# A change to a kernel

A Trainium2 kernel in raw Bass. Each change is traced through the code before it is run; then its result is given, and at the end why.

## The inputs

From the reference program:

~~~python
kernel_name = 'mk_conv_seq_d1_conv_nhwc96_fe286c'
_drawn_inputs = setup_inputs
def setup_inputs(seed: int = 0):
    np.random.seed(seed)
    _w = jnp.asarray
    def _rec_inputs():
        import jax
        import jax.numpy as jnp
        _gk = jax.random.key(seed)
        x = -9.26e-05 + 0.9999 * jax.random.normal(jax.random.fold_in(_gk, 1), (8, 512, 96, 96), jnp.float32)
        return x
    x = _rec_inputs()
    def _L0_conv_setup():
        import jax, jax.numpy as jnp
        import numpy as np
        B, C, H, W = (8, 512, 96, 96)
        CQ = C // 8
        NEG = jnp.float32(1e+30)
        ks = jax.random.split(jax.random.key(seed), 8)
        s = 0.05
        return {'x': jax.random.normal(ks[0], (B, C, H, W), jnp.float32), 'Wq': jax.random.normal(ks[1], (CQ, C), jnp.float32) * s, 'bq': jnp.zeros((CQ,), jnp.float32), 'Wk': jax.random.normal(ks[2], (CQ, C), jnp.float32) * s, 'bk': jnp.zeros((CQ,), jnp.float32), 'Wv': jax.random.normal(ks[3], (C, C), jnp.float32) * s, 'bv': jnp.zeros((C,), jnp.float32), 'gamma': jnp.full((1,), 0.1, jnp.float32)}
    _L0_conv_all = _L0_conv_setup()
    _L0_conv_in = {k: v for k, v in _L0_conv_all.items() if k in ('Wq', 'bq', 'Wk', 'bk', 'Wv', 'bv', 'gamma', )}
    del _L0_conv_all
    return {
        "x": x,
        "L0_conv_Wq": _L0_conv_in["Wq"],
        "L0_conv_bq": _L0_conv_in["bq"],
        "L0_conv_Wk": _L0_conv_in["Wk"],
        "L0_conv_bk": _L0_conv_in["bk"],
        "L0_conv_Wv": _L0_conv_in["Wv"],
        "L0_conv_bv": _L0_conv_in["bv"],
        "L0_conv_gamma": _L0_conv_in["gamma"],
    }
def setup_inputs(seed=0):
    import zlib
    import numpy as np
    out = dict(_drawn_inputs(seed))
    spreads = {'L0_conv_bq': (0.0, 0.321), 'L0_conv_bk': (0.0, 0.8), 'L0_conv_bv': (0.0, 0.8)}
    factors = {}
    for name, (base, spread) in spreads.items():
        noise = np.random.default_rng([zlib.crc32(name.encode()), seed]).standard_normal(out[name].shape)
        drawn = base * np.exp(spread * noise) if base else spread * noise
        out[name] = jnp.asarray(drawn.astype(out[name].dtype))
    for name, factor in factors.items():
        out[name] = (out[name] * factor).astype(out[name].dtype)
    return out
~~~

## The kernel

This version passes the check below.

~~~python
from contextlib import ExitStack
import concourse.bass as bass
from concourse import mybir
ALU = mybir.AluOpType
ACT = mybir.ActivationFunctionType
AX_X = mybir.AxisListType.X
F32 = mybir.dt.float32
F32R = mybir.dt.float32r
P = 128
N = 96
POS = N * N
ROWS = 4
CP = ROWS * N
CHUNKS = N // ROWS
ERING = 4
PRING = 3
PIECE = 2
PIECES = N // PIECE
CRING = 6
RRING = 3
CBANKS = 4
RBANKS = 3
A_FIRST, A_LAST = 6, 17
B_FIRST, B_LAST = 18, 22
B_EACH = 5
def a_chunks(n):
    return [2 * (n - A_FIRST), 2 * (n - A_FIRST) + 1] if A_FIRST <= n <= A_LAST else []
def b_groups(n):
    first = (n - B_FIRST) * B_EACH
    return list(range(first, min(first + B_EACH, CHUNKS))) if B_FIRST <= n <= B_LAST else []
def out_slot(n):
    return n % (CHUNKS - 1)
def criss_cross_attention(nc, x, x_col, x_row, wqk_t, wv_t, bqk, bv, gamma, out):
    B = x.shape[0]
    C = wv_t.shape[0]
    CT = C // P
    CQ = wqk_t.shape[1] // 2
    assert x.shape[1] == CHUNKS and x.shape[2] == P and x.shape[3] == CT * CP and 2 * CQ == P
    HALVES = 2
    halves = [slice(h * CT // HALVES, (h + 1) * CT // HALVES) for h in range(HALVES)]
    SLOT = CT * CP
    e_dram = nc.dram_tensor("e_scratch", (2, B, N, N, N), F32, kind="Internal").ap()
    ctx = ExitStack()
    with ctx:
        def sb(name, shape, dt=F32, at=None):
            return (at or ctx).enter_context(nc.sbuf_tensor(name, shape, dt))
        def sem(name):
            return ctx.enter_context(nc.semaphore(name))
        with ExitStack() as s1:
            XA = sb("XA", [P, 2, CT, CP], F32, s1)
            Sx = sb("Sx", [P, 2, CT, CP], F32R, s1)
            E = sb("E", [P, ERING, ROWS, N], F32, s1)
            KQ = sb("KQ", [P, POS], F32, s1)
            Kg = sb("Kg", [P, 2, CP], F32, s1)
            st = sb("st", [P, 4, N], F32, s1)
        with ExitStack() as s2:
            sb("below_raw", [P, 16, CT, CP], F32, s2)
            raw_v = sb("raw_v", [P, CT, C], F32, s2)
            raw_qk = sb("raw_qk", [P, CT, P], F32, s2)
        Y = sb("Y", [P, CHUNKS + 1, CT, CP])
        SX_SLOTS, E_SLOT, KQ_SLOT, KG_SLOT = (2, 3), 4, 5, 11
        Wv_hi = sb("Wv_hi", [P, CT, C], F32R)
        Wv_lo = sb("Wv_lo", [P, CT, C], F32R)
        Wqk_hi = sb("Wqk_hi", [P, CT, P], F32R)
        Wqk_lo = sb("Wqk_lo", [P, CT, P], F32R)
        XT_r = sb("XT_r", [P, RRING, PIECE, C])
        with ExitStack() as s3:
            XT_c = sb("XT_c", [P, CRING - RRING, PIECE, C], F32, s3)
        Sy = sb("Sy", [P, 2, CT, CP], F32R)
        Pe = sb("Pe", [N, PRING, ROWS, N])
        Pt = sb("Pt", [P, 2, CP])
        Q = sb("Q", [P, 2, CP])
        mx = sb("mx", [N, 2, N])
        zs = sb("zs", [N, 2, N])
        F = sb("F", [N, 2, N])
        ident = sb("ident", [N, N])
        bqk_sb = sb("bqk_sb", [P, 1])
        gamma_sb = sb("gamma_sb", [P, 1])
        bv_sb = sb("bv_sb", [P, CT])
        bank = [ctx.enter_context(nc.psum_tensor(f"bank{i}", [P, 512], F32)) for i in range(8)]
        oc_ps, or_ps, proj_ps = (*bank[0:3], bank[5]), bank[0:RBANKS], bank[3:5]
        ec_ps, t_ps = bank[5:7], bank[7]
        st_ps, f_ps = bank[5], bank[6]
        def qk_ps(a, m):
            return bank[3] if a == 0 and m % 2 else bank[5]
        def er_ps(a, m):
            return bank[4] if a == 0 and m % 2 else bank[6]
        def turns(a):
            return 2 if a == 0 else 1
        def column_piece(i):
            j = i % CRING
            return XT_r[:, j, :, :] if j < RRING else XT_c[:, j - RRING, :, :]
        wqk_in, wv_in, small_in = sem("wqk_in"), sem("wv_in"), sem("small_in")
        w_hi_made, w_lo_made, gbv_made = sem("w_hi_made"), sem("w_lo_made"), sem("gbv_made")
        ident_made, zeros_made = sem("ident_made"), sem("zeros_made")
        xt_zeroed, kg_zeroed = sem("xt_zeroed"), sem("kg_zeroed")
        xa_in = [sem(f"xa_in{j}") for j in range(2)]
        x_hi_made, x_lo_made, x_half_used = sem("x_hi_made"), sem("x_lo_made"), sem("x_half_used")
        qk_summed, kq_evicted = sem("qk_summed"), sem("kq_evicted")
        q_gathered, k_gathered = sem("q_gathered"), sem("k_gathered")
        e_summed, e_maxed, e_shifted = sem("e_summed"), sem("e_maxed"), sem("e_shifted")
        e_exped, c_masked, z_summed = sem("e_exped"), sem("c_masked"), sem("z_summed")
        e_stored = [sem(f"e_stored{j}") for j in range(ERING)]
        st_turned, st_step, st_exped = sem("st_turned"), sem("st_step"), sem("st_exped")
        f_turned, f_made = sem("f_turned"), sem("f_made")
        p_in = [sem(f"p_in{j}") for j in range(PRING)]
        p_scaled, p_turned, pt_made = sem("p_scaled"), sem("p_turned"), sem("pt_made")
        xtc_in = [sem(f"xtc_in{j}") for j in range(CRING)]
        xtr_in = [sem(f"xtr_in{j}") for j in range(RRING)]
        o_summed = sem("o_summed")
        c_moved_dve, c_moved_act, r_added = sem("c_moved_dve"), sem("c_moved_act"), sem("r_added")
        y_hi_made, y_lo_made = sem("y_hi_made"), sem("y_lo_made")
        proj_summed, out_made = sem("proj_summed"), sem("out_made")
        xres_in = [sem(f"xres_in{j}") for j in range(2)]
        out_stored = [sem(f"out_stored{j}") for j in range(2)]
        by_dma = (*xa_in, *e_stored, *p_in, *xtc_in, *xtr_in, *xres_in, *out_stored)
        by_pe = (x_half_used, qk_summed, e_summed, p_turned, o_summed, proj_summed)
        by_act = (x_hi_made, kq_evicted, q_gathered, e_exped, pt_made, c_moved_act, y_hi_made)
        by_dve = (x_lo_made, e_maxed, e_shifted, z_summed, c_moved_dve, r_added, y_lo_made, out_made, f_made)
        by_pool = (k_gathered, c_masked, p_scaled)
        START = {**{s: 16 for s in by_dma}, **{s: 8 for s in (*by_pe, *by_act, *by_dve, *by_pool)}}
        def past(s, n):
            return n + START[s]
        def e_no(a, i):
            return a * (2 * CHUNKS) + i + 1
        def p_no(b, i):
            return b * (2 * CHUNKS) + i + 1
        def o_no(b, i):
            return b * (2 * N) + i + 1
        def out_landed(eng, b, n):
            eng.wait_ge(out_stored[n % 2], past(out_stored[n % 2], 16 * (b * (CHUNKS // 2) + n // 2 + 1)))
        def e_landed(eng, a, i):
            eng.wait_ge(e_stored[i % ERING], past(e_stored[i % ERING], 16 * (a * (2 * CHUNKS // ERING) + i // ERING + 1)))
        def batches(eng, prologue, whole, last):
            prologue()
            for b in range(B - 1):
                whole(b)
            last(B - 1)
        block = ctx.enter_context(nc.Block())
        @block.sync
        def _(sp):
            for s in by_dma:
                sp.sem_inc(s, START[s])
            def load_xa(a, m, before=True):
                j = m % 2
                if m >= 2:
                    sp.wait_ge(x_lo_made, past(x_lo_made, (a * CHUNKS + m - 1) * HALVES))
                elif before:
                    out_landed(sp, a - 1, m)
                sp.dma_start(XA[:, j, :, :].rearrange("p t n -> p (t n)"), x[a, m, :, :]).then_inc(xa_in[j], 16)
            def store_row_energies(a, m):
                sp.wait_ge(e_exped, past(e_exped, e_no(a, m)))
                sp.dma_start(e_dram[1, a, :, m * ROWS:(m + 1) * ROWS, :], E[0:N, m % ERING, :, :])\
                    .then_inc(e_stored[m % ERING], 16)
            def store_column_energies(a, g):
                sp.wait_ge(c_masked, past(c_masked, a * CHUNKS + g + 1))
                sp.dma_start(e_dram[0, a, :, g * ROWS:(g + 1) * ROWS, :], E[0:N, g % ERING, :, :])\
                    .then_inc(e_stored[g % ERING], 16)
            def load_p(b, i):
                along, n = i // CHUNKS, i % CHUNKS
                sp.wait_ge(p_turned, past(p_turned, p_no(b, i - PRING)))
                e_landed(sp, b, n if along else CHUNKS + n)
                sp.dma_start(Pe[:, i % PRING, :, :], e_dram[along, b, :, n * ROWS:(n + 1) * ROWS, :])\
                    .then_inc(p_in[i % PRING], 16)
            def load_xtc(b, i):
                if i < RRING:
                    sp.wait_ge(o_summed, past(o_summed, o_no(b, -1)))
                elif i < CRING:
                    sp.wait_ge(proj_summed, past(proj_summed, b * (CHUNKS * CT)))
                else:
                    sp.wait_ge(o_summed, past(o_summed, o_no(b, (i - CRING) * PIECE + PIECE - 1)))
                sp.dma_start(column_piece(i)[0:N, :, :], x_col[b, :, i * PIECE:(i + 1) * PIECE, :])\
                    .then_inc(xtc_in[i % CRING], 16)
            def load_xtr(b, i):
                if i < RRING:
                    sp.wait_ge(o_summed, past(o_summed, o_no(b, (PIECES - CRING + i) * PIECE + PIECE - 1)))
                else:
                    sp.wait_ge(o_summed, past(o_summed, o_no(b, N + (i - RRING) * PIECE + PIECE - 1)))
                sp.dma_start(XT_r[0:N, i % RRING, :, :], x_row[b, :, i * PIECE:(i + 1) * PIECE, :])\
                    .then_inc(xtr_in[i % RRING], 16)
            def load_xres(b, n):
                if n in (0, CHUNKS - 1):
                    sp.wait_ge(x_lo_made, past(x_lo_made, min(b + (1 if n == 0 else 2), B) * CHUNKS * HALVES))
                    out_landed(sp, b - 1 if n == 0 else b, CHUNKS - 1 if n == 0 else 0)
                else:
                    sp.wait_ge(y_lo_made, past(y_lo_made, (b * CHUNKS + n) * HALVES))
                sp.dma_start(Y[:, out_slot(n), :, :].rearrange("p t n -> p (t n)"), x[b, n, :, :])\
                    .then_inc(xres_in[n % 2], 16)
            def store_out(b, n):
                sp.wait_ge(out_made, past(out_made, (b * CHUNKS + n + 1) * CT))
                sp.dma_start(out[b, n, :, :], Y[:, out_slot(n), :, :].rearrange("p t n -> p (t n)"))\
                    .then_inc(out_stored[n % 2], 16)
            def first_loads(b):
                for i in range(RRING):
                    load_xtc(b, i)
                for i in range(PRING):
                    load_p(b, i)
            def column_stage(b):
                for i in range(RRING, CRING):
                    load_xtc(b, i)
                load_xres(b, 0)
                for g in range(CHUNKS):
                    load_p(b, g + PRING)
                    for i in (2 * g + CRING, 2 * g + CRING + 1):
                        if i < PIECES:
                            load_xtc(b, i)
                        elif i < PIECES + RRING:
                            load_xtr(b, i - PIECES)
            def row_stage(b, more):
                load_p(b, CHUNKS + 3)
                load_xtr(b, 3)
                load_xtr(b, 4)
                load_p(b, CHUNKS + 4)
                load_xtr(b, 5)
                for n in range(CHUNKS):
                    a_now = a_chunks(n) if more else []
                    b_now = b_groups(n) if more else []
                    if n + 1 < CHUNKS:
                        load_xres(b, n + 1)
                    if more and n + 1 == A_FIRST:
                        load_xa(b + 1, 0)
                        load_xa(b + 1, 1)
                    if a_now and a_now[0]:
                        store_row_energies(b + 1, a_now[0] - 1)
                    if a_now and a_now[0] + 2 < CHUNKS:
                        load_xa(b + 1, a_now[0] + 2)
                    if 2 * n + 6 < PIECES:
                        load_xtr(b, 2 * n + 6)
                    if n + 5 < CHUNKS:
                        load_p(b, CHUNKS + n + 5)
                    if more and n == CHUNKS - 2:
                        first_loads(b + 1)
                    if a_now:
                        store_row_energies(b + 1, a_now[0])
                        if a_now[1] + 2 < CHUNKS:
                            load_xa(b + 1, a_now[1] + 2)
                    if b_now and b_now[0] == 0:
                        store_row_energies(b + 1, CHUNKS - 1)
                    for g in b_now[:3]:
                        store_column_energies(b + 1, g)
                    store_out(b, n)
                    if 2 * n + 7 < PIECES:
                        load_xtr(b, 2 * n + 7)
                    for g in b_now[3:]:
                        store_column_energies(b + 1, g)
            def prologue():
                sp.dma_start(raw_qk[:, :, :], wqk_t.rearrange("(t p) n -> p t n", p=P)).then_inc(wqk_in, 16)
                load_xa(0, 0, before=False)
                sp.dma_start(bqk_sb[:, :], bqk).then_inc(small_in, 16)
                sp.dma_start(gamma_sb[:, :], gamma.to_broadcast((P, 1))).then_inc(small_in, 16)
                sp.dma_start(bv_sb[:, :], bv).then_inc(small_in, 16)
                load_xa(0, 1, before=False)
                sp.dma_start(raw_v[:, :, :], wv_t.rearrange("(t p) n -> p t n", p=P)).then_inc(wv_in, 16)
                for m in range(CHUNKS):
                    if m + 2 < CHUNKS:
                        load_xa(0, m + 2)
                    if m:
                        store_row_energies(0, m - 1)
                store_row_energies(0, CHUNKS - 1)
                for g in range(CHUNKS):
                    store_column_energies(0, g)
                    if g == CHUNKS // 2:
                        first_loads(0)
            def whole(b):
                column_stage(b)
                row_stage(b, True)
            def last(b):
                column_stage(b)
                row_stage(b, False)
            batches(sp, prologue, whole, last)
            for j in range(2):
                sp.wait_ge(out_stored[j], past(out_stored[j], 16 * (CHUNKS // 2) * B))
        @block.gpsimd
        def _(pool):
            for s in by_pool:
                pool.sem_inc(s, START[s])
            def gather_k(a, g):
                if g == 0:
                    pool.wait_ge(kq_evicted, past(kq_evicted, (a + 1) * CHUNKS))
                    pool.wait_ge(kg_zeroed, a + 1)
                pool.wait_ge(e_summed, past(e_summed, e_no(a, CHUNKS + g - 2)))
                src = KQ[0:CQ, :].rearrange("p (h w) -> p w h", w=N)[:, g * ROWS:(g + 1) * ROWS, :]
                nc.gpsimd.tensor_copy(Kg[0:CQ, g % 2, :].rearrange("p (w h) -> p w h", w=ROWS), src)\
                    .then_inc(k_gathered, 1)
            def zero_kg(a, before=True):
                if before:
                    out_landed(pool, a - 1, KG_SLOT)
                    pool.wait_ge(p_scaled, past(p_scaled, p_no(a - 1, CHUNKS + B_FIRST + 3)))
                nc.gpsimd.memset(Kg[CQ:P, :, :], 0.0).then_inc(kg_zeroed, 1)
                pool.wait_ge(kg_zeroed, a + 1)
            def mask(a, g):
                pool.wait_ge(e_exped, past(e_exped, e_no(a, CHUNKS + g)))
                at = E[0:N, g % ERING, :, :]
                nc.gpsimd.affine_select(out=at, in_=at, compare_op=ALU.not_equal, fill=0.0, base=0,
                                        pattern=[[0, ROWS], [-1, N]], channel_multiplier=1).then_inc(c_masked, 1)
            def scale(b, i):
                along, n = i // CHUNKS, i % CHUNKS
                if n == 0:
                    pool.wait_ge(f_made, past(f_made, b * 2 + along + 1))
                pool.wait_ge(p_in[i % PRING], past(p_in[i % PRING], 16 * (b * (2 * CHUNKS // PRING) + i // PRING + 1)))
                f = F[:, along, n * ROWS:(n + 1) * ROWS].unsqueeze(2).to_broadcast((N, ROWS, N))
                nc.gpsimd.tensor_tensor(Pe[:, i % PRING, :, :], Pe[:, i % PRING, :, :], f, ALU.mult)\
                    .then_inc(p_scaled, 1)
            def zero_xt(b):
                pool.wait_ge(proj_summed, past(proj_summed, b * (CHUNKS * CT)))
                nc.gpsimd.memset(XT_c[N:P, :, :, :], 0.0).then_inc(xt_zeroed, 1)
            def column_stage(b):
                for i in range(PRING):
                    scale(b, i)
                zero_xt(b)
                for g in range(CHUNKS):
                    scale(b, g + PRING)
            def row_stage(b, more):
                scale(b, CHUNKS + 3)
                for n in range(CHUNKS):
                    b_now = b_groups(n) if more else []
                    if b_now and b_now[0] == 0:
                        zero_kg(b + 1)
                        gather_k(b + 1, 0)
                        gather_k(b + 1, 1)
                    for g in b_now[:3]:
                        if g + 2 < CHUNKS:
                            gather_k(b + 1, g + 2)
                        mask(b + 1, g)
                    if n + 4 < CHUNKS:
                        scale(b, CHUNKS + n + 4)
                    for g in b_now[3:]:
                        if g + 2 < CHUNKS:
                            gather_k(b + 1, g + 2)
                        mask(b + 1, g)
            def prologue():
                nc.gpsimd.memset(ident[:, :], 0.0).then_inc(ident_made, 1)
                pool.wait_ge(ident_made, 1)
                nc.gpsimd.affine_select(out=ident[:, :], in_=ident[:, :], compare_op=ALU.not_equal, fill=1.0,
                                        base=0, pattern=[[-1, N]], channel_multiplier=1).then_inc(ident_made, 1)
                pool.wait_ge(ident_made, 2)
                nc.gpsimd.memset(Q[CQ:P, :, :], 0.0).then_inc(zeros_made, 1)
                pool.wait_ge(zeros_made, 1)
                nc.gpsimd.memset(Pt[N:P, :, :], 0.0).then_inc(zeros_made, 1)
                nc.gpsimd.memset(XT_r[N:P, :, :, :], 0.0).then_inc(zeros_made, 1)
                pool.wait_ge(zeros_made, 3)
                zero_kg(0, before=False)
                gather_k(0, 0)
                gather_k(0, 1)
                for g in range(CHUNKS):
                    if g + 2 < CHUNKS:
                        gather_k(0, g + 2)
                    mask(0, g)
            def whole(b):
                column_stage(b)
                row_stage(b, True)
            def last(b):
                column_stage(b)
                row_stage(b, False)
            batches(pool, prologue, whole, last)
        @block.scalar
        def _(act):
            for s in by_act:
                act.sem_inc(s, START[s])
            def round_x(a, m, before=True):
                j = m % 2
                act.wait_ge(xa_in[j], past(xa_in[j], 16 * (a * (CHUNKS // 2) + m // 2 + 1)))
                if m == 0 and before:
                    for slot in SX_SLOTS:
                        out_landed(act, a - 1, slot)
                for h, cts in enumerate(halves):
                    if h == 0:
                        act.wait_ge(x_half_used, past(x_half_used, a * CHUNKS + m))
                    else:
                        act.wait_ge(qk_summed, past(qk_summed, a * CHUNKS + m))
                    nc.scalar.activation(Sx[:, 0, cts, :], XA[:, j, cts, :], ACT.Copy).then_inc(x_hi_made, 1)
            def evict_kq(a, m, before=True):
                ps = qk_ps(a, m)
                act.wait_ge(qk_summed, past(qk_summed, a * CHUNKS + m + 1))
                act.wait_ge(e_summed, past(e_summed, e_no(a, m - 2)))
                if m % 4 == 0 and before:
                    out_landed(act, a - 1, KQ_SLOT + m // 4)
                nc.scalar.activation(KQ[:, m * CP:(m + 1) * CP], ps[:, 0:CP], ACT.Identity, bias=bqk_sb[:, :])
                nc.scalar.activation(Q[0:CQ, m % 2, :], ps[CQ:P, 0:CP], ACT.Identity, bias=bqk_sb[CQ:P, :])\
                    .then_inc(kq_evicted, 1)
            def exponentials(a, i):
                act.wait_ge(e_shifted, past(e_shifted, e_no(a, i)))
                at = E[0:N, i % ERING, :, :]
                nc.scalar.activation(at, at, ACT.Exp).then_inc(e_exped, 1)
            def gather_q(a, g):
                if g == 0:
                    act.wait_ge(kq_evicted, past(kq_evicted, (a + 1) * CHUNKS))
                act.wait_ge(e_summed, past(e_summed, e_no(a, CHUNKS + g - 2)))
                src = KQ[CQ:P, :].rearrange("p (h w) -> p w h", w=N)[:, g * ROWS:(g + 1) * ROWS, :]
                nc.scalar.activation(Q[0:CQ, g % 2, :].rearrange("p (w h) -> p w h", w=ROWS), src, ACT.Copy)\
                    .then_inc(q_gathered, 1)
            def copy_turned(b, i):
                act.wait_ge(p_turned, past(p_turned, p_no(b, i)))
                act.wait_ge(o_summed, past(o_summed, o_no(b, (i - 2) * ROWS + ROWS - 1)))
                nc.scalar.activation(Pt[0:N, i % 2, :], t_ps[0:N, 0:CP], ACT.Copy).then_inc(pt_made, 1)
            def move_column(b, i):
                act.wait_ge(o_summed, past(o_summed, o_no(b, i)))
                to = Y[:, 1:, :, :].rearrange("p n t (r w) -> p t n r w", w=N)[:, :, :, :, i]
                for t in range(CT):
                    last = nc.scalar.activation(
                        to[:, t, :, :], oc_ps[i % CBANKS][:, t * N:(t + 1) * N].rearrange("p (n r) -> p n r", r=ROWS),
                        ACT.Copy)
                last.then_inc(c_moved_act, 1)
            def round_y(b, n):
                act.wait_ge(r_added, past(r_added, b * N + (n + 1) * ROWS))
                act.wait_ge(proj_summed, past(proj_summed, (b * CHUNKS + n) * CT))
                if n == 0:
                    act.wait_ge(o_summed, past(o_summed, o_no(b, N - 1)))
                for cts in halves:
                    nc.scalar.activation(Sy[:, 0, cts, :], Y[:, n + 1, cts, :], ACT.Copy).then_inc(y_hi_made, 1)
            def factors(a):
                act.wait_ge(st_step, a * 8 + 3)
                nc.scalar.activation(st[0:N, 1:3, :], st[0:N, 1:3, :], ACT.Exp).then_inc(st_exped, 1)
            def column_stage(b):
                copy_turned(b, 0)
                for j in range(2):
                    out_landed(act, b - 1, CHUNKS - 3 + j)
                act.wait_ge(y_lo_made, past(y_lo_made, b * CHUNKS * HALVES))
                for i in range(ERING):
                    e_landed(act, b, 2 * CHUNKS - ERING + i)
                act.wait_ge(f_made, past(f_made, b * 2 + 2))
                for g in range(CHUNKS):
                    copy_turned(b, g + 1)
                    move_column(b, g * ROWS + 1)
                    move_column(b, g * ROWS + 3)
            def row_stage(b, more):
                copy_turned(b, CHUNKS + 1)
                round_y(b, 0)
                copy_turned(b, CHUNKS + 2)
                for n in range(CHUNKS):
                    a_now = a_chunks(n) if more else []
                    b_now = b_groups(n) if more else []
                    if a_now:
                        evict_kq(b + 1, a_now[0])
                        round_x(b + 1, a_now[1])
                        exponentials(b + 1, a_now[0])
                        evict_kq(b + 1, a_now[1])
                    if more and n + 1 == A_FIRST:
                        round_x(b + 1, 0)
                    if a_now and a_now[1] + 1 < CHUNKS:
                        round_x(b + 1, a_now[1] + 1)
                    if b_now and b_now[0] == 0:
                        gather_q(b + 1, 0)
                        gather_q(b + 1, 1)
                    for g in b_now[:3]:
                        if g + 2 < CHUNKS:
                            gather_q(b + 1, g + 2)
                        exponentials(b + 1, CHUNKS + g)
                    if n + 1 < CHUNKS:
                        round_y(b, n + 1)
                    if n + 3 < CHUNKS:
                        copy_turned(b, CHUNKS + n + 3)
                    if a_now:
                        exponentials(b + 1, a_now[1])
                    for g in b_now[3:]:
                        if g + 2 < CHUNKS:
                            gather_q(b + 1, g + 2)
                        exponentials(b + 1, CHUNKS + g)
                if more:
                    factors(b + 1)
            def prologue():
                act.wait_ge(wqk_in, 16)
                nc.scalar.activation(Wqk_hi[:, :, :], raw_qk[:, :, :], ACT.Copy).then_inc(w_hi_made, 1)
                round_x(0, 0, before=False)
                act.wait_ge(small_in, 48)
                for m in range(CHUNKS):
                    if m + 1 < CHUNKS:
                        round_x(0, m + 1)
                    evict_kq(0, m, before=False)
                    if m:
                        exponentials(0, m - 1)
                exponentials(0, CHUNKS - 1)
                gather_q(0, 0)
                gather_q(0, 1)
                for g in range(CHUNKS):
                    if g + 2 < CHUNKS:
                        gather_q(0, g + 2)
                    exponentials(0, CHUNKS + g)
                factors(0)
            def whole(b):
                column_stage(b)
                row_stage(b, True)
            def last(b):
                column_stage(b)
                row_stage(b, False)
            batches(act, prologue, whole, last)
        @block.vector
        def _(dve):
            for s in by_dve:
                dve.sem_inc(s, START[s])
            def low_x(a, m):
                for h, cts in enumerate(halves):
                    dve.wait_ge(x_hi_made, past(x_hi_made, (a * CHUNKS + m) * HALVES + h + 1))
                    nc.vector.tensor_tensor(Sx[:, 1, cts, :], XA[:, m % 2, cts, :], Sx[:, 0, cts, :].bitcast(F32),
                                            ALU.subtract).then_inc(x_lo_made, 1)
            def low_y(b, n, h):
                dve.wait_ge(y_hi_made, past(y_hi_made, (b * CHUNKS + n) * HALVES + h + 1))
                nc.vector.tensor_tensor(Sy[:, 1, halves[h], :], Y[:, n + 1, halves[h], :],
                                        Sy[:, 0, halves[h], :].bitcast(F32), ALU.subtract).then_inc(y_lo_made, 1)
            def shift(a, i, before=True):
                along, n = 1 - i // CHUNKS, i % CHUNKS
                src = er_ps(a, n) if along else ec_ps[n % 2]
                ps = src[0:N, 0:CP].rearrange("p (r n) -> p r n", r=ROWS)
                m = mx[:, along, n * ROWS:(n + 1) * ROWS]
                dve.wait_ge(e_summed, past(e_summed, e_no(a, i)))
                nc.vector.tensor_reduce(m, ps, AX_X, ALU.max).then_inc(e_maxed, 1)
                if i == 0 and before:
                    out_landed(dve, a - 1, E_SLOT)
                e_landed(dve, a, i - ERING)
                dve.wait_ge(e_maxed, past(e_maxed, e_no(a, i)))
                nc.vector.tensor_tensor(E[0:N, i % ERING, :, :], ps, m.unsqueeze(2).to_broadcast((N, ROWS, N)),
                                        ALU.subtract).then_inc(e_shifted, 1)
            def sum_z(a, i):
                along, n = 1 - i // CHUNKS, i % CHUNKS
                if along:
                    dve.wait_ge(e_exped, past(e_exped, e_no(a, i)))
                else:
                    dve.wait_ge(c_masked, past(c_masked, a * CHUNKS + n + 1))
                nc.vector.tensor_reduce(zs[:, along, n * ROWS:(n + 1) * ROWS], E[0:N, i % ERING, :, :], AX_X, ALU.add)\
                    .then_inc(z_summed, 1)
            def factors(a, before=True):
                turned = st_ps[0:N, 0:2 * N].rearrange("p (k n) -> p k n", k=2)
                dve.wait_ge(st_turned, a + 1)
                if before:
                    out_landed(dve, a - 1, KG_SLOT)
                nc.vector.tensor_tensor(st[0:N, 0, :], turned[:, 0, :], mx[:, 0, :], ALU.max).then_inc(st_step, 1)
                dve.wait_ge(st_step, a * 8 + 1)
                nc.vector.tensor_tensor(st[0:N, 1, :], mx[:, 0, :], st[0:N, 0, :], ALU.subtract).then_inc(st_step, 1)
                nc.vector.tensor_tensor(st[0:N, 2, :], turned[:, 0, :], st[0:N, 0, :], ALU.subtract)\
                    .then_inc(st_step, 1)
            def factors_of_columns(a):
                turned = st_ps[0:N, 0:2 * N].rearrange("p (k n) -> p k n", k=2)
                steps = a * 8
                dve.wait_ge(z_summed, past(z_summed, e_no(a, 2 * CHUNKS - 1)))
                dve.wait_ge(st_exped, a + 1)
                nc.vector.tensor_tensor(st[0:N, 3, :], turned[:, 1, :], st[0:N, 2, :], ALU.mult).then_inc(st_step, 1)
                nc.vector.tensor_tensor(st[0:N, 0, :], st[0:N, 1, :], zs[:, 0, :], ALU.mult).then_inc(st_step, 1)
                dve.wait_ge(st_step, steps + 5)
                nc.vector.tensor_tensor(st[0:N, 0, :], st[0:N, 0, :], st[0:N, 3, :], ALU.add).then_inc(st_step, 1)
                nc.vector.tensor_scalar(st[0:N, 1:3, :], st[0:N, 1:3, :], gamma_sb[0:N, 0:1], None, ALU.mult)\
                    .then_inc(st_step, 1)
                dve.wait_ge(st_step, steps + 7)
                nc.vector.reciprocal(st[0:N, 3, :], st[0:N, 0, :]).then_inc(st_step, 1)
                dve.wait_ge(st_step, steps + 8)
                dve.wait_ge(p_scaled, past(p_scaled, p_no(a, -1)))
                nc.vector.tensor_tensor(F[:, 0, :], st[0:N, 1, :], st[0:N, 3, :], ALU.mult).then_inc(f_made, 1)
                nc.vector.tensor_tensor(st[0:N, 0, :], st[0:N, 2, :], st[0:N, 3, :], ALU.mult).then_inc(f_turned, 1)
            def factors_of_rows(a):
                dve.wait_ge(f_turned, a * 2 + 2)
                nc.vector.tensor_copy(F[:, 1, :], f_ps[0:N, 0:N]).then_inc(f_made, 1)
            def move_column(b, i):
                dve.wait_ge(o_summed, past(o_summed, o_no(b, i)))
                to = Y[:, 1:, :, :].rearrange("p n t (r w) -> p t n r w", w=N)[:, :, :, :, i]
                for t in range(CT):
                    last = nc.vector.tensor_copy(
                        to[:, t, :, :], oc_ps[i % CBANKS][:, t * N:(t + 1) * N].rearrange("p (n r) -> p n r", r=ROWS))
                last.then_inc(c_moved_dve, 1)
            def add_row(b, n, r):
                i = n * ROWS + r
                dve.wait_ge(o_summed, past(o_summed, o_no(b, N + i)))
                at = Y[:, n + 1, :, r * N:(r + 1) * N]
                nc.vector.tensor_tensor(at, or_ps[i % RBANKS][:, 0:CT * N].rearrange("p (t n) -> p t n", t=CT), at,
                                        ALU.add).then_inc(r_added, 1)
            def finish(b, n, c):
                dve.wait_ge(proj_summed, past(proj_summed, (b * CHUNKS + n) * CT + c + 1))
                if c == 0:
                    j = n % 2
                    dve.wait_ge(xres_in[j], past(xres_in[j], 16 * (b * (CHUNKS // 2) + n // 2 + 1)))
                at = Y[:, out_slot(n), c, :]
                nc.vector.scalar_tensor_tensor(at, proj_ps[c % 2][:, 0:CP], bv_sb[:, c:c + 1], at,
                                               op0=ALU.add, op1=ALU.add).then_inc(out_made, 1)
            def column_stage(b):
                for j in range(2):
                    out_landed(dve, b - 1, CHUNKS - 3 + j)
                for i in range(ERING):
                    e_landed(dve, b, 2 * CHUNKS - ERING + i)
                for g in range(CHUNKS):
                    move_column(b, g * ROWS)
                    move_column(b, g * ROWS + 2)
            def row_stage(b, more):
                dve.wait_ge(c_moved_act, past(c_moved_act, (b + 1) * (N // 2)))
                for r in range(ROWS):
                    add_row(b, 0, r)
                add_row(b, 1, 0)
                low_y(b, 0, 0)
                add_row(b, 1, 1)
                low_y(b, 0, 1)
                add_row(b, 1, 2)
                add_row(b, 1, 3)
                for n in range(CHUNKS):
                    a_now = a_chunks(n) if more else []
                    b_now = b_groups(n) if more else []
                    turn_now = more and n == CHUNKS - 1
                    finish(b, n, 0)
                    if b_now and b_now[0]:
                        sum_z(b + 1, CHUNKS + b_now[0] - 1)
                    if a_now:
                        low_x(b + 1, a_now[1])
                        shift(b + 1, a_now[0])
                    if b_now:
                        shift(b + 1, CHUNKS + b_now[0])
                    if turn_now:
                        sum_z(b + 1, 2 * CHUNKS - 1)
                        factors(b + 1)
                    finish(b, n, 1)
                    if b_now:
                        shift(b + 1, CHUNKS + b_now[1])
                        sum_z(b + 1, CHUNKS + b_now[0])
                    if turn_now:
                        factors_of_columns(b + 1)
                    if a_now:
                        sum_z(b + 1, a_now[0])
                    finish(b, n, 2)
                    if a_now:
                        if a_now[1] + 1 < CHUNKS:
                            low_x(b + 1, a_now[1] + 1)
                        shift(b + 1, a_now[1])
                    if more and n + 1 == A_FIRST:
                        low_x(b + 1, 0)
                    if b_now:
                        shift(b + 1, CHUNKS + b_now[2])
                        sum_z(b + 1, CHUNKS + b_now[1])
                    if turn_now:
                        factors_of_rows(b + 1)
                    finish(b, n, 3)
                    if n + 1 < CHUNKS:
                        low_y(b, n + 1, 0)
                    if n + 2 < CHUNKS:
                        add_row(b, n + 2, 0)
                    if n + 1 < CHUNKS:
                        low_y(b, n + 1, 1)
                    if n + 2 < CHUNKS:
                        add_row(b, n + 2, 1)
                    if b_now:
                        shift(b + 1, CHUNKS + b_now[3])
                        sum_z(b + 1, CHUNKS + b_now[2])
                    if n + 2 < CHUNKS:
                        add_row(b, n + 2, 2)
                        add_row(b, n + 2, 3)
                    if a_now:
                        sum_z(b + 1, a_now[1])
                    for g in b_now[4:]:
                        shift(b + 1, CHUNKS + g)
                        sum_z(b + 1, CHUNKS + g - 1)
            def prologue():
                dve.wait_ge(w_hi_made, 1)
                nc.vector.tensor_tensor(Wqk_lo[:, :, :], raw_qk[:, :, :], Wqk_hi[:, :, :].bitcast(F32),
                                        ALU.subtract).then_inc(w_lo_made, 1)
                low_x(0, 0)
                dve.wait_ge(wv_in, 16)
                nc.vector.tensor_copy(Wv_hi[:, :, :], raw_v[:, :, :]).then_inc(w_hi_made, 1)
                dve.wait_ge(w_hi_made, 2)
                nc.vector.tensor_tensor(Wv_lo[:, :, :], raw_v[:, :, :], Wv_hi[:, :, :].bitcast(F32), ALU.subtract)\
                    .then_inc(w_lo_made, 1)
                dve.wait_ge(small_in, 48)
                nc.vector.tensor_scalar(bv_sb[:, :], bv_sb[:, :], gamma_sb[:, 0:1], None, ALU.mult)\
                    .then_inc(gbv_made, 1)
                dve.wait_ge(gbv_made, 1)
                for m in range(CHUNKS):
                    if m + 1 < CHUNKS:
                        low_x(0, m + 1)
                    shift(0, m, before=False)
                    if m:
                        sum_z(0, m - 1)
                sum_z(0, CHUNKS - 1)
                for g in range(CHUNKS):
                    shift(0, CHUNKS + g)
                    if g:
                        sum_z(0, CHUNKS + g - 1)
                sum_z(0, 2 * CHUNKS - 1)
                factors(0, before=False)
                factors_of_columns(0)
                factors_of_rows(0)
            def whole(b):
                column_stage(b)
                row_stage(b, True)
            def last(b):
                column_stage(b)
                row_stage(b, False)
            batches(dve, prologue, whole, last)
        @block.tensor
        def _(pe):
            for s in by_pe:
                pe.sem_inc(s, START[s])
            def project_kq(a, m):
                ps = qk_ps(a, m)
                pe.wait_ge(kq_evicted, past(kq_evicted, a * CHUNKS + m + 1 - turns(a)))
                if m == 0:
                    pe.wait_ge(f_made, past(f_made, a * 2))
                for ct in range(CT):
                    if ct % (CT // HALVES) == 0:
                        pe.wait_ge(x_lo_made, past(x_lo_made, (a * CHUNKS + m) * HALVES + ct // (CT // HALVES) + 1))
                    for n, (w, lo) in enumerate(((Wqk_hi, 0), (Wqk_hi, 1), (Wqk_lo, 0))):
                        last = nc.tensor.matmul(ps[:, 0:CP], w[:, ct, :], Sx[:, lo, ct, :],
                                                start=(ct == 0 and n == 0), stop=(ct == CT - 1 and n == 2))
                    if ct == CT // HALVES - 1:
                        last.then_inc(x_half_used, 1)
                last.then_inc(qk_summed, 1)
            def row_energies(a, m):
                pe.wait_ge(kq_evicted, past(kq_evicted, a * CHUNKS + m + 1))
                pe.wait_ge(e_shifted, past(e_shifted, e_no(a, m - turns(a))))
                for r in range(ROWS):
                    last = nc.tensor.matmul(er_ps(a, m)[0:N, r * N:(r + 1) * N], Q[:, m % 2, r * N:(r + 1) * N],
                                            KQ[:, m * CP + r * N:m * CP + (r + 1) * N], start=True, stop=True)
                last.then_inc(e_summed, 1)
            def column_energies(a, g):
                pe.wait_ge(q_gathered, past(q_gathered, a * CHUNKS + g + 1))
                pe.wait_ge(k_gathered, past(k_gathered, a * CHUNKS + g + 1))
                pe.wait_ge(e_shifted, past(e_shifted, e_no(a, CHUNKS + g - 2)))
                for r in range(ROWS):
                    last = nc.tensor.matmul(ec_ps[g % 2][0:N, r * N:(r + 1) * N], Q[:, g % 2, r * N:(r + 1) * N],
                                            Kg[:, g % 2, r * N:(r + 1) * N], start=True, stop=True)
                last.then_inc(e_summed, 1)
            def turn_stats(a):
                pe.wait_ge(z_summed, past(z_summed, e_no(a, CHUNKS - 1)))
                pe.wait_ge(e_shifted, past(e_shifted, e_no(a, 2 * CHUNKS - 1)))
                nc.tensor.transpose(st_ps[0:N, 0:N], mx[:, 1, :], ident[:, :])
                nc.tensor.transpose(st_ps[0:N, N:2 * N], zs[:, 1, :], ident[:, :]).then_inc(st_turned, 1)
            def turn_factors(a):
                pe.wait_ge(f_turned, a * 2 + 1)
                nc.tensor.transpose(f_ps[0:N, 0:N], st[0:N, 0, :], ident[:, :]).then_inc(f_turned, 1)
            def turn(b, i):
                pe.wait_ge(p_scaled, past(p_scaled, p_no(b, i)))
                pe.wait_ge(pt_made, past(pt_made, p_no(b, i - 1)))
                for r in range(ROWS):
                    last = nc.tensor.transpose(t_ps[0:N, r * N:(r + 1) * N], Pe[:, i % PRING, r, :], ident[:, :])
                last.then_inc(p_turned, 1)
            def attend_column(b, g, r):
                i = g * ROWS + r
                j, u = i // PIECE, i % PIECE
                if r == 0:
                    pe.wait_ge(pt_made, past(pt_made, p_no(b, g)))
                if u == 0:
                    pe.wait_ge(xtc_in[j % CRING],
                               past(xtc_in[j % CRING], 16 * (b * (PIECES // CRING) + j // CRING + 1)))
                moved = c_moved_act if r % 2 else c_moved_dve
                pe.wait_ge(moved, past(moved, b * (N // 2) + (i - CBANKS) // 2 + 1))
                for ct in range(CT):
                    last = nc.tensor.matmul(oc_ps[i % CBANKS][:, ct * N:(ct + 1) * N],
                                            column_piece(j)[:, u, ct * P:(ct + 1) * P], Pt[:, g % 2, r * N:(r + 1) * N],
                                            start=True, stop=True)
                last.then_inc(o_summed, 1)
            def attend_row(b, n, r):
                i = n * ROWS + r
                j, u = i // PIECE, i % PIECE
                if r == 0:
                    pe.wait_ge(pt_made, past(pt_made, p_no(b, CHUNKS + n)))
                if u == 0:
                    pe.wait_ge(xtr_in[j % RRING],
                               past(xtr_in[j % RRING], 16 * (b * (PIECES // RRING) + j // RRING + 1)))
                if i < RBANKS:
                    pe.wait_ge(c_moved_act, past(c_moved_act, (b + 1) * (N // 2)))
                    pe.wait_ge(c_moved_dve, past(c_moved_dve, (b + 1) * (N // 2)))
                else:
                    pe.wait_ge(r_added, past(r_added, b * N + i - RBANKS + 1))
                for ct in range(CT):
                    last = nc.tensor.matmul(or_ps[i % RBANKS][:, ct * N:(ct + 1) * N],
                                            XT_r[:, j % RRING, u, ct * P:(ct + 1) * P],
                                            Pt[:, n % 2, r * N:(r + 1) * N], start=True, stop=True)
                last.then_inc(o_summed, 1)
            def project(b, n, c):
                pe.wait_ge(out_made, past(out_made, (b * CHUNKS + n) * CT + c - 1))
                at = slice(c * P, (c + 1) * P)
                for ct in range(CT):
                    if c == 0 and ct % (CT // HALVES) == 0:
                        pe.wait_ge(y_lo_made, past(y_lo_made, (b * CHUNKS + n) * HALVES + ct // (CT // HALVES) + 1))
                    for k, (w, lo) in enumerate(((Wv_hi, 0), (Wv_hi, 1), (Wv_lo, 0))):
                        last = nc.tensor.matmul(proj_ps[c % 2][:, 0:CP], w[:, ct, at], Sy[:, lo, ct, :],
                                                start=(ct == 0 and k == 0), stop=(ct == CT - 1 and k == 2))
                last.then_inc(proj_summed, 1)
            def column_stage(b):
                turn(b, 0)
                pe.wait_ge(r_added, past(r_added, b * N))
                pe.wait_ge(f_made, past(f_made, b * 2 + 2))
                for g in range(CHUNKS):
                    turn(b, g + 1)
                    for r in range(ROWS):
                        if g * ROWS + r == RRING * PIECE:
                            pe.wait_ge(xt_zeroed, b + 1)
                        attend_column(b, g, r)
            def row_stage(b, more):
                for n in range(2):
                    turn(b, CHUNKS + n + 1)
                    for r in range(ROWS):
                        attend_row(b, n, r)
                for n in range(CHUNKS):
                    a_now = a_chunks(n) if more else []
                    b_now = b_groups(n) if more else []
                    turn_now = more and n == CHUNKS - 1
                    if a_now:
                        project_kq(b + 1, a_now[0])
                    project(b, n, 0)
                    if a_now:
                        row_energies(b + 1, a_now[0])
                    if b_now:
                        column_energies(b + 1, b_now[0])
                    if turn_now:
                        turn_stats(b + 1)
                    project(b, n, 1)
                    if a_now:
                        project_kq(b + 1, a_now[1])
                    if b_now:
                        column_energies(b + 1, b_now[1])
                    project(b, n, 2)
                    if a_now:
                        row_energies(b + 1, a_now[1])
                    if b_now:
                        column_energies(b + 1, b_now[2])
                    if turn_now:
                        turn_factors(b + 1)
                    project(b, n, 3)
                    if n + 3 < CHUNKS:
                        turn(b, CHUNKS + n + 3)
                    if n + 2 < CHUNKS:
                        attend_row(b, n + 2, 0)
                        attend_row(b, n + 2, 1)
                    if b_now:
                        column_energies(b + 1, b_now[3])
                    if n + 2 < CHUNKS:
                        attend_row(b, n + 2, 2)
                        attend_row(b, n + 2, 3)
                    for g in b_now[4:]:
                        column_energies(b + 1, g)
            def prologue():
                pe.wait_ge(w_lo_made, 1)
                project_kq(0, 0)
                pe.wait_ge(zeros_made, 3)
                for m in range(CHUNKS):
                    if m + 1 < CHUNKS:
                        project_kq(0, m + 1)
                    row_energies(0, m)
                for g in range(CHUNKS):
                    column_energies(0, g)
                pe.wait_ge(w_lo_made, 2)
                pe.wait_ge(ident_made, 2)
                turn_stats(0)
                turn_factors(0)
            def whole(b):
                column_stage(b)
                row_stage(b, True)
            def last(b):
                column_stage(b)
                row_stage(b, False)
            batches(pe, prologue, whole, last)
def kernel(**inputs):
    import numpy as np
    import concourse.bacc as bacc
    from concourse.bass_utils import run_bass_kernel_spmd
    w = {k: np.asarray(v) for k, v in inputs.items()}
    x = w["x"]
    B, C, H, W = x.shape
    arrays = {
        "x": np.ascontiguousarray(x.reshape(B, C // P, P, CHUNKS, CP).transpose(0, 3, 2, 1, 4))
               .reshape(B, CHUNKS, P, C // P * CP),
        "x_col": np.ascontiguousarray(x.transpose(0, 2, 3, 1)),
        "x_row": np.ascontiguousarray(x.transpose(0, 3, 2, 1)),
        "wqk_t": np.ascontiguousarray(np.concatenate([w["L0_conv_Wk"], w["L0_conv_Wq"]], 0).T),
        "wv_t": np.ascontiguousarray(w["L0_conv_Wv"].T),
        "bqk": np.concatenate([w["L0_conv_bk"], w["L0_conv_bq"]])[:, None],
        "bv": np.ascontiguousarray(w["L0_conv_bv"].reshape(C // P, P).T),
        "gamma": w["L0_conv_gamma"][None, :],
    }
    nc = bacc.Bacc("TRN2", target_bir_lowering=False, num_devices=1)
    args = [nc.dram_tensor(f"in_{k}", a.shape, F32, kind="ExternalInput").ap() for k, a in arrays.items()]
    out = nc.dram_tensor("out", arrays["x"].shape, F32, kind="ExternalOutput").ap()
    criss_cross_attention(nc, *args, out)
    r = run_bass_kernel_spmd(nc, [{f"in_{k}": a for k, a in arrays.items()}], core_ids=[0])
    o = r.results[0]["out"].reshape(B, CHUNKS, P, C // P, CP)
    return np.ascontiguousarray(o.transpose(0, 3, 2, 1, 4)).reshape(B, C, H, W)
~~~

## The check

Each version is built for the chip and then run in the instruction-level simulator with its race detector on. The run must end, and the outputs must be finite and agree with the reference within bounds. A version can fail by a data race, a semaphore race, a deadlock, NaN or inf, wrong values, a read of memory that it has not written, or a refusal by the build. The simulator fills memory that was never written with NaN and refuses most reads of bytes that still belong to an earlier tile.

## Change 1, to the kernel above

~~~diff
--- before.py
+++ after.py
@@ -186,10 +186,6 @@
                     sp.wait_ge(y_lo_made, past(y_lo_made, (b * CHUNKS + n) * HALVES))
                 sp.dma_start(Y[:, out_slot(n), :, :].rearrange("p t n -> p (t n)"), x[b, n, :, :])\
                     .then_inc(xres_in[n % 2], 16)
-            def store_out(b, n):
-                sp.wait_ge(out_made, past(out_made, (b * CHUNKS + n + 1) * CT))
-                sp.dma_start(out[b, n, :, :], Y[:, out_slot(n), :, :].rearrange("p t n -> p (t n)"))\
-                    .then_inc(out_stored[n % 2], 16)
             def first_loads(b):
                 for i in range(RRING):
                     load_xtc(b, i)
@@ -238,7 +234,6 @@
                         store_row_energies(b + 1, CHUNKS - 1)
                     for g in b_now[:3]:
                         store_column_energies(b + 1, g)
-                    store_out(b, n)
                     if 2 * n + 7 < PIECES:
                         load_xtr(b, 2 * n + 7)
                     for g in b_now[3:]:
@@ -408,6 +403,11 @@
                     act.wait_ge(o_summed, past(o_summed, o_no(b, N - 1)))
                 for cts in halves:
                     nc.scalar.activation(Sy[:, 0, cts, :], Y[:, n + 1, cts, :], ACT.Copy).then_inc(y_hi_made, 1)
+            def store_out(b, n):
+                act.wait_ge(out_made, past(out_made, (b * CHUNKS + n + 1) * CT))
+                out_landed(act, b, n - 2)
+                act.dma_start(out[b, n, :, :], Y[:, out_slot(n), :, :].rearrange("p t n -> p (t n)"))\
+                    .then_inc(out_stored[n % 2], 16)
             def factors(a):
                 act.wait_ge(st_step, a * 8 + 3)
                 nc.scalar.activation(st[0:N, 1:3, :], st[0:N, 1:3, :], ACT.Exp).then_inc(st_exped, 1)
@@ -448,6 +448,9 @@
                         exponentials(b + 1, CHUNKS + g)
                     if n + 1 < CHUNKS:
                         round_y(b, n + 1)
+                    if more and n == CHUNKS - 1:
+                        factors(b + 1)
+                    store_out(b, n)
                     if n + 3 < CHUNKS:
                         copy_turned(b, CHUNKS + n + 3)
                     if a_now:
@@ -456,8 +459,6 @@
                         if g + 2 < CHUNKS:
                             gather_q(b + 1, g + 2)
                         exponentials(b + 1, CHUNKS + g)
-                if more:
-                    factors(b + 1)
             def prologue():
                 act.wait_ge(wqk_in, 16)
                 nc.scalar.activation(Wqk_hi[:, :, :], raw_qk[:, :, :], ACT.Copy).then_inc(w_hi_made, 1)
~~~

### Trace

1. Hunks, in order.
   - `store_out` and its call leave the SP stream.
   - A new `store_out` on ACT waits `out_made`, then `out_landed(act, b, n - 2)`, then issues the same DMA from Y, incrementing `out_stored[n % 2]`.
   - It is called after `round_y(b, n + 1)` and before `copy_turned(b, CHUNKS + n + 3)`.
   - `factors(b + 1)` moves from after the loop to just before the store at n=23.

2. Legality. The DMA is a plain fp32 SBUF-to-DRAM copy. The Trainium skill (DMA: Bandwidth & Descriptors) names SP and ACT as HWDGE issuers. Shapes are unchanged and nothing is allocated. This closes.

3. First stores. Can ACT's increments mix with SP's `sp.sem_inc(s, START[s])`? For b=0, n=0, `out_landed(act, 0, -2)` uses semaphore 0, with threshold 16+16*(0-1+1)=16. For n=1, index -1 gives semaphore 1 and also 16. Both follow the initial increment. At n=2 the threshold is 32, after store 0; at n=23 it is 16+16*11=192, after store 21. At b=1, n=0 it is 16+192=208, after store 22. At most one store per parity is in flight, so no wait on `out_stored` can be filled by a mixture.

4. Does ACT block on `out_made` for something it issues later? Ordinary n: `finish(b,n,0..3)` needs `project(b,n,*)`, `y_lo_made` for n, and `xres_in` for n. `round_y(n)` was issued in the previous trip and `load_xres(n)` in SP trip n-1.
   - n=6: before `finish(...,3)` DVE runs `shift(0)`, `sum_z(0)`, `low_x(1)`, `low_x(2)` and `shift(1)`. ACT issues `evict_kq(0)`, `round_x(1)`, `exponentials(0)`, `evict_kq(1)` and `round_x(2)` before the store. `sum_z(1)`, needing the later exponential, stands after finish 3.
   - n=18: DVE needs shifts 0, 1, 2 and sums 0, 1 before finish 3. ACT has gathered 0..4 and exponentiated 0..2 before storing. Group 3 comes after finish 3.
   - n=19: shift of group 7 needs E slot 3, stored as group 3 by SP in trip 18, following ACT's exponential after store 18. No cycle.

5. n=23: `factors_of_columns` precedes `finish(b,23,2)` and waits `st_exped`. The moved ACT `factors` runs before store 23. It waits for step 3 of `st_step`, produced by DVE `factors` before finish 1. `turn_stats` needs the group 23 results, whose exponential ran in ACT trip 22. This closes; leaving `factors` after the store would have formed a cycle.

6. Landing waits reached by ACT itself. `round_x(b+1,0)` in trip 5 waits slots 2 and 3, already issued. `evict_kq` m=0 in trip 6 waits slot 5, m=4 in trip 8 waits slot 6, and m=20 in trip 16 waits slot 10. Each store was issued earlier on ACT. The next column stage waits stores 21 and 22.

7. Orders that SP lost. Normal `load_xres(n+1)` waits for `low_y(n)`, which follows `finish(n-1,3)` on DVE, so the previous same-parity `xres_in` wait has passed. Is n+1=23 covered? It waits only `x_lo_made` and store 0. With `more`, SP trip 21 waits for masks of groups 15..19; groups 18 and 19 lie behind ACT store 21, hence behind finish 21.

8. In the last batch those masks are absent. Load 23 can be issued after `low_y(21)`, while DVE has not yet taken the `xres_in[1]` wait for load 21. The removed SP `out_made` wait supplied that order. The skill says completion is not FIFO per issuing engine and that two DMAs sharing one semaphore can mix their counts, so this is a real hardware concern. Will the checker reject it? The passing code had a similar form: `store_out` 0 and 2 on SP share `out_stored[0]`, with no landing wait between them, and later SP loads wait for store 0. That version passed, so same-queue DMAs on one semaphore appear tolerated. Loads 21 and 23 are likewise both on SP, one full projection trip apart. This remains the main risk, not closed by a wait.

9. Data orders. `load_xres(23)` overwrites slot 0 after `out_landed(sp,b,0)`. XA slots 0 and 1 await stores 0 and 1. The store reads Y after all four finishes. The next `load_xres(0)` awaits store 23. `load_xtr`, `load_p`, `load_xtc` and the energy stores retain their own waits. SP's final landing waits still cover both totals.

10. Forecast: no cycle and no unordered data access is found. The riskiest new access is ACT's read of Y, closed by `act.wait_ge(out_made, ...)`. A semaphore race on `xres_in[1]` at loads 21 and 23 of the last batch is the remaining alternative. A pass is more likely, given what the checker accepted for a similar pattern.

Verdict before the run: it passes the check (chance of passing: 71 in 100).

### Result

The version failed with a semaphore race.

~~~text
SemaphoreRace: DVE (I-23026) waits for semaphore $158 xres_in1 >= 1536, which can be met by SP (I-4307) (incremented it to 1536) and also by SP (I-4316) (incremented it to 1552): on hardware the wait may pass after either.
~~~

## Trying a fix

Step 8 found it: 1536 is 16+16*(7*12+10+1), DVE's `xres_in1` wait in finish(7,21,0); SP's 1552 is load 23. A repair can order load 23 behind that wait; `out_made` from that finish supplies it. Other loads keep `y_lo_made`.

~~~diff
--- before.py
+++ after.py
@@ -183,4 +183,6 @@
                     sp.wait_ge(x_lo_made, past(x_lo_made, min(b + (1 if n == 0 else 2), B) * CHUNKS * HALVES))
                     out_landed(sp, b - 1 if n == 0 else b, CHUNKS - 1 if n == 0 else 0)
+                    if n == CHUNKS - 1:
+                        sp.wait_ge(out_made, past(out_made, (b * CHUNKS + n - 2) * CT + 1))
                 else:
                     sp.wait_ge(y_lo_made, past(y_lo_made, (b * CHUNKS + n) * HALVES))
~~~

DVE increments `out_made` for finish 21, column tile 0, only after passing its `xres_in[1]` wait, so load 23 can no longer fill that count. The original SP stream waited for all of finish 21 at this place, and finish 21 needs nothing SP issues later, so no cycle arises. The stores stay on ACT with one in flight per parity. The remaining risk is another order lost with the removed SP waits that this message hid. Chance of passing: 91 in 100.

The patched version passed the check.

The pass confirms that the `out_made` wait cures the race; the patched version was not run on a chip. It gives up issuing load 23 before `finish(b, 21, 0)` and is redundant in earlier batches. "Other loads keep `y_lo_made`" is false for load 0, which waits for `x_lo_made` and store 23 of the batch before. The forecast's "column tile 0" is output-channel tile 0. The stores stay on ACT.

## Why change 1 failed

By the checker's rule, an increment that a wait did not count must be ordered after that wait or after the increments it counted. In the last batch the latest DVE step that SP has waited for when it issues load 23 is `low_y(21)`, through load 22. It precedes `finish(21, 0)`, which holds the first wait for load 21, so neither held. Before the change, the `out_made` wait in SP's `store_out(b, 21)` supplied the order. The Trainium skill (DMA: Bandwidth & Descriptors) describes the same mixed count; a chip could add stale bytes of slot 21 (not run).

The trace in hindsight. Step 8 found the exact pair, batch and lost wait, then dismissed them: "same-queue DMAs on one semaphore appear tolerated." That was inferred from stores 0 and 2 in the passing version, without showing that their waits stood in the same relation to both increments. The message refutes a general exemption, since both increments it names come from SP.

The step also cited the skill's warning about shared semaphores and then set an analogy above it. Calling the loads "one full projection trip apart" gave distance in time, not order.

Step 10 therefore ranked an open order below a pass. Step 3 holds for the stores, where ACT's landing wait separates those of one parity. Step 7 holds for the earlier batches, and the patched version supplies what the last batch lacked.

To carry over. When a change takes a wait off the queue that issues loads sharing a semaphore, as here with the moved store's `out_made` wait, check in every branch and in the last batch that each load is still ordered after the consumer's wait for the previous load on that semaphore, or after that load has landed. Being issued from the same queue does not supply that order.
